# A change to a kernel

A Trainium2 kernel in raw Bass. Each change is traced through the code before it is run; then its result is given, and at the end why.

## The inputs

From the reference program:

~~~python
kernel_name = 'mk_gnn_preln_d2_gnn_r32_a035f3'
~~~

The reference program's inputs, by name, type and shape:

~~~text
x: float32 [50000, 128]
src: int32 [50000]
dst: int32 [50000]
edge_attr_50: float32 [50000, 50]
edge_weight: float32 [50000]
L1_gnn_We1: float32 [50, 128]
L1_gnn_be1: float32 [128]
L1_gnn_We2: float32 [128, 128]
L1_gnn_be2: float32 [128]
L1_gnn_Wn1: float32 [128, 128]
L1_gnn_bn1: float32 [128]
L1_gnn_Wn2: float32 [128, 128]
L1_gnn_bn2: float32 [128]
~~~

## The kernel

This version passes the check below. Parts that the changes do not touch are left out, as marked.

~~~python
import concourse.bass as bass
from concourse import mybir
from contextlib import ExitStack
ALU = mybir.AluOpType
ACT = mybir.ActivationFunctionType
F32 = mybir.dt.float32
F16 = mybir.dt.float16
BF16 = mybir.dt.bfloat16
I32 = mybir.dt.int32
N = 50000
D = 128
DE = 50
P = 128
Q = 32
T = N // P
TAIL = N - P * T
K = 10
NG = T // K
PAIRS = K // 2
RING = 8
ACT_K = 2
PACE = {1: 3, 2: 1}
AHEAD = {1: 4}
DEEP = 16
ZW = 132
# ... lines 26 to 28 left out
RSQRT_STEPS = 1 + 4 * NEWTON
# ... lines 30 to 34 left out
        self.eng, self.sem, self.start, self.n, self.waited = None, sem, 0, 0, waited
    def link(self, instruction, scalar=False):
        instruction.then_inc(self.sem, 1)
        self.n += 1
        self.eng.wait_ge(self.sem, self.start + self.n)
        if self.waited and scalar:
            self.eng.sem_inc(self.waited, 1)
    def enter(self, i, per_turn, first=0):
        self.before = self.start + self.n - first * per_turn
        self.start, self.n, self.per_turn = i * per_turn + self.before, 0, per_turn
    def leave(self, turns):
        assert self.n == self.per_turn, (self.n, self.per_turn)
        self.start, self.n = self.before + turns * self.per_turn, 0
def build(nc, x, src, dst, src_by_tile, dst_by_tile, attr_t, edge_weight, we1, be1, we2, be2, wn1, bn1, wn2, bn2, out):
    main = P * T
    with ExitStack() as ctx:
# ... lines 51 to 54 left out
        g_table = nc.dram_tensor("g_table", (N, D), F32).ap()
        z_table = nc.dram_tensor("z_table", (N + P, ZW), F32).ap()
        m_table = nc.dram_tensor("m_table", (N + P, D), F32).ap()
# ... lines 58 to 63 left out
        eps_d_all = sb("eps_d_all", [P, T + 1])
        ident = sb("ident", [P, P])
        before = sb("before", [P, 3 * P])
        spare_row = sb("spare_row", [P, 1])
        zeros = sb("zeros", [P, K * D])
        w1e, w2e, w1n, w2n = sb("w1e", [DE, D]), sb("w2e", [D, D]), sb("w1n", [D, D]), sb("w2n", [D, D])
        b1e, b1n = sb("b1e", [D, 1]), sb("b1n", [D, 1])
        b2e, b2n = sb("b2e", [3 * Q, D]), sb("b2n", [P, D])
# ... lines 72 to 74 left out
        steps, pool_steps = Steps(sem("dve_steps")), Steps(sem("pool_steps"), pool_waited)
# ... lines 76 to 104 left out
        ln_steps = 5 + RSQRT_STEPS
        def pairs(tiles):
            return [range(j, min(j + 2, tiles)) for j in range(0, tiles, 2)]
        def size(g):
            if isinstance(g, int) and g >= NG:
                return (1, TAIL) if g == NG else (0, 0)
            return K, P
        def node_groups(eng, group, steps=None, per_group=0):
# ... lines 113 to 123 left out
                def buf(name_, shape):
                    return stack.enter_context(nc.sbuf_tensor(name_ + name, shape, F32))
                def flag(name_):
                    return stack.enter_context(nc.semaphore(name_ + name))
# ... lines 128 to 133 left out
            def load(self, sp, g, i, b, tiles, n):
                sp.dma_start(self.rows[0:n, b, 0:tiles, :], node_rows(self.table, g, tiles)).then_inc(self.rows_in[b], 16)
# ... lines 136 to 140 left out
            def norm(self, to, b, js, n):
                for j in js:
                    at = b * K + j
                    last = nc.scalar.activation(to[0:n, b, j, :], self.rows[0:n, b, j, 0:D], ACT.Relu,
                                                scale=self.coef[0:n, 0, at:at + 1], bias=self.coef[0:n, 1, at:at + 1])
                return last
            def coefficients(self, e, steps, g, b, slot, many, tiles, n, stage="both"):
# ... lines 148 to 165 left out
                    pair_of_groups(b, 0, b, stage if b < self.ahead else "both")
# ... lines 167 to 169 left out
                        pair_of_groups(i * RING + b, i, b, "both")
# ... lines 171 to 173 left out
                    pair_of_groups(i * RING + at, i, at, "both")
# ... lines 175 to 178 left out
        def node_group_ahead(g, i, b, m):
            to = g + m, i + (b + m) // RING, (b + m) % RING, *size(g + m)
            return to if to[3] else None
        def node_rows(table, g, tiles):
            if tiles == 1:
                return table[main:N, :].rearrange("(t p) d -> p t d", t=1)
            return rows(table)[:, bass.ds(g * K, K), :]
# ... lines 186 to 188 left out
        with ExitStack() as ph:
            hot_q = ph.enter_context(nc.sbuf_tensor("hot_q", [P, 3, P, K], BF16))
            hot_r = ph.enter_context(nc.sbuf_tensor("hot_r", [P, 3, K, T + 1], BF16))
            iota_q = ph.enter_context(nc.sbuf_tensor("iota_q", [P, P, K], F16))
            q_short = ph.enter_context(nc.sbuf_tensor("q_short", [P, T + 1], F16))
            iota_r = ph.enter_context(nc.sbuf_tensor("iota_r", [P, T + 1], F16))
# ... lines 195 to 199 left out
            r_now = ph.enter_context(nc.sbuf_tensor("r_now1", [P, 3, K], F32))
            deg = ph.enter_context(nc.psum_tensor("deg", [P, 512], F32))
# ... lines 202 to 204 left out
            squares = ph.enter_context(nc.sbuf_tensor("squares", [P, ACT_K, T + 1], BF16))
# ... lines 206 to 213 left out
            def _(sp):
                sp.wait_ge(pads_set, PADS)
                for held, edges in ((src_i, src), (dst_i, dst), (ew, edge_weight)):
                    sp.dma_start(held[:, 0:T], edges[0:main].rearrange("(p t) -> p t", t=T)).then_inc(edges_in, 16)
                    sp.dma_start(held[0:TAIL, T:T + 1], edges[main:N].rearrange("(p t) -> p t", t=1)).then_inc(edges_in, 16)
# ... lines 219 to 228 left out
                for b, (table, at, n) in enumerate(((z_table, N, P // 2), (z_table, N + P // 2, P // 2),
                                                    (m_table, main, TAIL // 2), (m_table, main + TAIL // 2, TAIL // 2))):
                    sp.dma_start(table[at:at + n, :], zeros[0:n, 0:table.shape[1]]).then_inc(stored[b], 16)
                for b in range(4, RING):
                    sp.dma_start(m_table[N + b:N + b + 1, :], zeros[0:1, 0:D]).then_inc(stored[b], 16)
            @block.gpsimd
            def _(pool):
# ... lines 236 to 242 left out
                               allow_small_or_imprecise_dtypes=True).then_inc(consts_set, 1)
                nc.gpsimd.memset(zeros[:, :], 0.0).then_inc(consts_set, 1)
                nc.gpsimd.memset(before[:, :], 1.0).then_inc(consts_set, 1)
                nc.gpsimd.memset(ident[:, :], 0.0).then_inc(consts_set, 1)
                pool.wait_ge(consts_set, 6)
# ... lines 248 to 254 stand in the diff
                pool.wait_ge(weights_in, 16 * 8)
                pool_steps.link(nc.gpsimd.tensor_copy(rest[:, :], b2e[:, :]))
                for quadrant in range(3):
                    pool_steps.link(nc.gpsimd.tensor_copy(b2e_terms[:, 0:D], rest[:, :]))
                    for at in range(quadrant + 1, 3):
# ... lines 260 to 267 left out
            def _(dve):
                steps.eng = dve
                steps.link(nc.vector.memset(first_rows[:, :], 0.0))
                for at in range(0, 3 * Q, Q):
                    nc.vector.memset(first_rows[at:at + 1, :], 1.0).then_inc(rows_set, 1)
# ... lines 273 to 294 left out
                with dve.Fori(0, NG // 3) as i:
                    for b in range(3):
# ... lines 297 to 303 left out
                        for j in range(K - ACT_K):
                            last = nc.vector.tensor_scalar(hot_r[:, b, j, :], iota_r[:, :], r_now[:, b, j:j + 1], None,
# ... lines 306 to 344 left out
            def _(act):
                act.wait_ge(consts_set, CONSTS)
                with act.Fori(0, NG // 3) as i:
                    for b in range(3):
                        g = i * 3 + b
                        act.wait_ge(r_ready, g + 1)
                        for m in range(ACT_K):
                            at = K - ACT_K + m
                            last = nc.scalar.activation(squares[:, m, :], iota_r[:, :], ACT.Square,
# ... lines 354 to 359 left out
        with ExitStack() as ph:
            def buf(name, shape, dt=F32):
                return ph.enter_context(nc.sbuf_tensor(name, shape, dt))
            def flag(name):
                return ph.enter_context(nc.semaphore(name))
# ... lines 365 to 371 left out
            def _(sp):
                def group(g, i, b, tiles, n):
                    sp.wait_ge(z_ready, g + 1)
                    if to := node_group_ahead(g, i, b, RING):
                        nodes_1.load(sp, *to)
                    sp.dma_start(node_rows(g_table, g, tiles), gt[0:n, b, 0:tiles, :]).then_inc(stored[b], 16)
                    sp.dma_start(node_rows(z_table[0:N, :], g, tiles), zt[0:n, b, 0:tiles, :]).then_inc(stored[b], 16)
# ... lines 379 to 386 left out
            def _(dve):
# ... lines 388 to 390 left out
                def group(g, i, b, tiles, n):
                    if to := node_group_ahead(g, i, b, AHEAD[1]):
                        nodes_1.stats(dve, *to[:3], range(to[3]), to[4]).then_inc(nodes_1.stats_ready, 1)
                    dve.wait_ge(stored[b], i * 32 + 16)
                    nc.vector.tensor_copy(zt[0:n, b, 0:tiles, D], d_all[0:n, bass.ds(g * K, tiles)])
                    steps.link(nc.vector.tensor_copy(s_now[0:n, b, 0:tiles], s_all[0:n, bass.ds(g * K, tiles)]))
                    dve.wait_ge(g_ready, g + 1)
                    for j in range(tiles):
                        last = nc.vector.scalar_tensor_tensor(
                            out=zt[0:n, b, j, 0:D], in0=xt[0:n, b, j, :], scalar=s_now[0:n, b, j:j + 1],
                            in1=gt[0:n, b, j, :], op0=ALU.mult, op1=ALU.add)
                    last.then_inc(z_ready, 1)
# ... lines 403 to 407 left out
            def _(act):
                def group(g, i, b, tiles, n):
                    act.wait_ge(nodes_1.coef_ready, g + 1)
                    act.wait_ge(stored[b], i * 32 + 16)
                    nodes_1.norm(gt, b, range(tiles), n).then_inc(g_ready, 1)
                node_groups(act, group)
        def edge_layer(layer):
            mlp = layer == 2
# ... lines 416 to 418 left out
            with ExitStack() as ph:
                def buf(name, shape, dt=F32):
                    return ph.enter_context(nc.sbuf_tensor(f"{name}_{layer}", shape, dt))
                def bank(name):
                    return ph.enter_context(nc.psum_tensor(f"{name}_{layer}", [P, 2 * P], F32))
                def flag(name):
                    return ph.enter_context(nc.semaphore(f"{name}_{layer}"))
                got = buf("got", [P, 2, K, width])
                sums = buf("sums", [P, 2, K, sum_width])
# ... lines 428 to 434 stand in the diff
                pair_sums = [bank(f"pair_sums{b}") for b in range(2)]
                indices_staged = flag("indices_staged")
                spread_in = [flag(f"spread_in{b}") for b in range(2)]
                look = 2 if mlp else 1
                gathered = [[flag(f"gathered{b}_{k}") for k in range(1 if mlp else PAIRS)] for b in range(2)]
                compared = flag("compared")
                rows_picked = flag("rows_picked")
                summed = flag("summed")
                sums_ready = flag("sums_ready")
                sums_added = flag("sums_added")
                added = flag("added")
                waited = flag("waited")
                if mlp:
                    ea = buf("ea", [DE, 2, K * P])
                    hidden = buf("hidden", [P, 2, 2 * P])
                    normed = buf("normed", [P, 2, K, D])
                    message = buf("message", [P, 2, 2, D])
                    st, small = buf("st", [P, 2 * K, 6]), buf("small", [P, 4, 2 * K])
                    coef, eps_d = buf("coef", [P, 2, 2, 2 * K]), buf("eps_d", [P, 2 * K])
                    zr, un = buf("zr", [P, 2, K, ZW]), buf("un", [P, 2, K, D])
# ... lines 455 to 460 stand in the diff
                    ea_in = [flag(f"ea_in{b}") for b in range(2)]
                    hid_summed = flag("hid_summed")
                    hid_ready = flag("hid_ready")
# ... lines 464 to 484 stand in the diff
                        return (1, TAIL) if g == NG else (0, 0)
                    return K, P
                def pair_ahead(g, i, b, k, m):
# ... lines 488 to 493 stand in the diff
                        def edges(k, pair):
                            return (slice(2 * k * P, 2 * k * P + len(pair) * n),
                                    bass.ds(g * (K * P) + 2 * k * P, len(pair) * n))
                        for k, pair in enumerate(pairs(tiles)):
                            held, at = edges(k, pair)
                            sp.wait_ge(added, g * PAIRS + (k + PACE[layer]))
                            sp.sem_inc(waited, 1)
                            sp.wait_ge(compared, g * PAIRS + (k + 1))
                            sp.sem_inc(waited, 1)
                            sp.dma_start(spread[:, b, held],
                                         keys_by_tile[at].partition_broadcast(P)).then_inc(spread_in[b], 16)
                            if not mlp and tiles == K:
                                sp.dma_start(rows(m_table)[:, bass.ds(g * K + 2 * k, 2), :],
# ... lines 507 to 515 stand in the diff
                                held, at = edges(k, pair)
# ... lines 517 to 534 stand in the diff
                    pool.sem_inc(added, 3 * PAIRS - 1)
                    at = N + (P // 2 if mlp else 0)
                    pool.dma_start(m_table[at:at + P // 2, :], zeros[0:P // 2, 0:D]).then_inc(sums_added, 16)
                    def gather(b, j, n):
                        got_in = gathered[b][0 if mlp else j // 2]
# ... lines 540 to 542 left out
                    def group(g, i, b, tiles, n):
                        ahead, ahead_n = size(g + look)
                        to = b if mlp else 1 - b
                        for k, pair in enumerate(pairs(tiles)):
                            if k == 0 and ahead:
# ... lines 548 to 550 left out
                                else:
                                    pool.wait_ge(summed, g * PAIRS + (PAIRS + 1))
                                pool.sem_inc(waited, 1)
# ... lines 554 to 556 left out
                            pool.wait_ge(sums_added, (g * PAIRS + k) * 32 + 16)
                            pool.sem_inc(added, 1)
                            if k == 0:
                                pool.wait_ge(rows_picked, g + 1)
                            pool.wait_ge(sums_ready, g * PAIRS + (k + 3))
                            pool.sem_inc(waited, 1)
                            for j in pair:
                                pool.indirect_dma_start(
                                    sums_table[:, :], bass.IndirectOffsetOnAxis(sums_at[0:n, b, j:j + 1], axis=0),
                                    sums[0:n, b, j, :], None, compute_op=ALU.add).then_inc(sums_added, 16)
# ... lines 567 to 571 left out
                    pool.wait_ge(sums_added, 16 * (T + 2))
                @block.vector
                def _(dve):
                    steps.eng = dve
# ... lines 576 to 581 stand in the diff
                    def stage_keys(g, i, b, tiles, n):
                        cols = bass.ds(g * K, tiles)
                        if not mlp:
                            nc.vector.tensor_copy(weight[0:n, b, 0:tiles], ew[0:n, cols])
                        steps.link(nc.vector.tensor_copy(key[0:n, b, 0:tiles], key_f[0:n, cols]))
                        dve.wait_ge(spread_in[b], i * 16 * PAIRS + 16 * len(pairs(tiles)))
                        dve.wait_ge(summed, g * PAIRS + 1)
                    def compare(g, b, k, tiles, n):
                        dve.wait_ge(compared, g * PAIRS + (k + PAIRS))
                        for m, j in enumerate(pairs(tiles)[k]):
                            others = n if tiles == 1 else (m + 1) * P
# ... lines 593 to 605 stand in the diff
                    def pick_rows(g, b, tiles, n):
                        dve.wait_ge(compared, g * PAIRS + (len(pairs(tiles)) + PAIRS + 1))
# ... lines 608 to 623 stand in the diff
                            last = nc.vector.bn_stats(st[0:n, j, :], got[0:n, b, j, 0:D])
                        steps.link(last)
                        layernorm_coefficients(nc.vector, steps, n, both, eps_d[0:n, 0:both], None, st, small,
# ... lines 627 to 640 stand in the diff
                            dve.wait_ge(normed_ready, g + 1)
                        dve.wait_ge(filter_ready, p + 3)
                        dve.wait_ge(summed, p + PAIRS)
                        nc.vector.tensor_tensor(
                            message[0:n, (b + k) % 2, 0:len(pair), :], normed[0:n, b, pair[0]:pair[-1] + 1, :],
                            filter_p[(b + k) % 2][0:n, 0:len(pair) * D].rearrange("p (j d) -> p j d", d=D),
                            ALU.mult).then_inc(message_ready, 1)
                    def group(g, i, b, tiles, n):
                        nxt, nxt_n = size(g + 1)
                        if size(g + 2)[0]:
                            if not mlp:
                                for got_in in gathered[b]:
                                    dve.wait_ge(got_in, i * 32 + 32)
                            stage_indices(g + 2, b, *size(g + 2))
                        if nxt:
                            dve.wait_ge(rows_picked, g + 1)
                            stage_keys(g + 1, i + b, 1 - b, nxt, nxt_n)
                        for k in range(PAIRS):
                            if mlp and k < len(pairs(tiles)):
# ... lines 660 to 665 stand in the diff
                                norm(g + 1, i + b, 1 - b, nxt, nxt_n)
                        if nxt:
                            pick_rows(g + 1, 1 - b, nxt, nxt_n)
                    for g in range(2):
                        stage_indices(g, g, K, P)
                    stage_keys(0, 0, 0, K, P)
                    for k in range(PAIRS):
# ... lines 673 to 685 stand in the diff
                        for b in range(2):
# ... lines 687 to 704 stand in the diff
                        act.wait_ge(hid_summed, p + (PAIRS + 2))
                        act.wait_ge(filter_ready, p + 1)
                        nc.scalar.activation(hidden[:, (b + k) % 2, 0:len(pair) * n],
                                             hidden_p[(b + k) % 2][:, 0:len(pair) * n], ACT.Silu,
                                             bias=b1e[:, 0:1]).then_inc(hid_ready, 1)
                    def group(g, i, b, tiles, n):
                        for k, pair in enumerate(pairs(tiles)):
                            p = g * PAIRS + k
# ... lines 713 to 729 stand in the diff
                    pe.sem_inc(summed, PAIRS + 1)
# ... lines 731 to 736 stand in the diff
                        pe.wait_ge(hid_ready, p + 1)
                        cols = len(pair) * n
                        nc.tensor.matmul(hidden_p[(b + k) % 2][:, 0:cols], w1e[:, :],
                                         ea[:, b, 2 * k * P:2 * k * P + cols],
                                         start=True, stop=True).then_inc(hid_summed, 1)
                    def make_filter(p, g, i, b, k, pair, n):
                        bank_ = filter_p[(b + k) % 2]
                        pe.wait_ge(message_ready, p + 1)
                        nc.tensor.matmul(bank_[0:n, 0:len(pair) * D], first_rows[:, 0:n], b2e_terms[:, 0:len(pair) * D],
                                         start=True, stop=False, skip_group_check=True)
                        pe.wait_ge(hid_ready, p + 3)
                        for m in range(len(pair)):
                            last = nc.tensor.matmul(bank_[0:n, m * D:(m + 1) * D],
                                                    hidden[:, (b + k) % 2, m * n:(m + 1) * n], w2e[:, :],
                                                    start=False, stop=(m == len(pair) - 1), skip_group_check=True)
                        last.then_inc(filter_ready, 1)
# ... lines 753 to 771 stand in the diff
                                nc.tensor.matmul(bank_[:, 0:D], same_[:, P:2 * P], data[1], start=False, stop=True)
                                last = nc.tensor.matmul(bank_[:, D:2 * D], same_[:, 2 * P:3 * P], data[1],
                                                        start=True, stop=True)
                            last.then_inc(summed, 1)
# ... lines 776 to 782 left out
        uo = sb("uo", [P, DEEP, K, D])
        u_in = [sem(f"u_in{slot}") for slot in range(DEEP)]
        edge_layer(2)
        with ExitStack() as ph:
            def buf(name, shape, dt=F32):
                return ph.enter_context(nc.sbuf_tensor(name, shape, dt))
            def flag(name):
                return ph.enter_context(nc.semaphore(name))
# ... lines 791 to 900 stand in the diff
                            last = nc.tensor.matmul(bank_[0:n, m * D:(m + 1) * D],
                                                    hidden[:, (b + k) % 2, m * n:(m + 1) * n], w2n[:, :],
# ... lines 903 to 910 stand in the diff
def kernel(**inputs):
    import numpy as np
    import concourse.bacc as bacc
    from concourse.bass_utils import run_bass_kernel_spmd
# ... lines 915 to 930 left out
~~~

## The check

Each version is built for the chip and then run in the instruction-level simulator with its race detector on. The run must end, and the outputs must be finite and agree with the reference within bounds. A version can fail by a data race, a semaphore race, a deadlock, NaN or inf, wrong values, a read of memory that it has not written, or a refusal by the build. The simulator fills memory that was never written with NaN and refuses most reads of bytes that still belong to an earlier tile.

## Change 1, to the kernel above

~~~diff
--- before.py
+++ after.py
@@ -248,7 +248,7 @@
                 nc.gpsimd.affine_select(out=ident[:, :], in_=ident[:, :], compare_op=ALU.not_equal, fill=1.0, base=0,
                                         pattern=[[-1, P]], channel_multiplier=1).then_inc(consts_set, 1)
                 for at in (0, 2 * P):
-                    nc.gpsimd.affine_select(out=before[:, at:at + P], in_=before[:, at:at + P], compare_op=ALU.is_gt,
+                    nc.gpsimd.affine_select(out=before[:, at:at + P], in_=before[:, at:at + P], compare_op=ALU.is_ge,
                                             fill=0.0, base=0, pattern=[[-1, P]],
                                             channel_multiplier=1).then_inc(consts_set, 1)
                 pool_steps.eng = pool
@@ -428,7 +428,6 @@
                 spread = buf("spread", [P, 2, K * P], I32)
                 same = buf("same", [P, 2, PAIRS, 3 * P])
                 dup = buf("dup", [P, K])
-                junk = buf("junk", [P, 2, 3 * P], BF16)
                 gather_at, sums_at = buf("gather_at", [P, 2, K], I32), buf("sums_at", [P, 2, K], I32)
                 key, weight = buf("key", [P, 2, K]), buf("weight", [P, 2, K])
                 detour = buf("detour", [P, K])
@@ -455,6 +454,10 @@
                     r_now = buf("r_now", [P, 2, K])
                     rows_in = [flag(f"rows_in{b}") for b in range(2)]
                     u_normed, u_ready = flag("u_normed"), flag("u_ready")
+                    un_p = [bank(f"un_p{k}") for k in range(PAIRS)]
+                    turned_sums = buf("turned_sums", [P, 2, 2 * P])
+                    weighed_p = [bank(f"weighed_p{b}") for b in range(2)]
+                    turned_ready, weighed = flag("turned_ready"), flag("weighed")
                     u_stored = [flag(f"u_stored{b}") for b in range(2)]
                     hidden_p = [bank(f"hidden_p{b}") for b in range(2)]
                     filter_p = [bank(f"filter_p{b}") for b in range(2)]
@@ -464,21 +467,22 @@
                     filter_ready, message_ready = flag("filter_ready"), flag("message_ready")
                     coef_ready, normed_ready = flag("coef_ready"), flag("normed_ready")
                 else:
+                    junk = buf("junk", [P, 2, 3 * P], BF16)
                     cleared, fill_set = flag("cleared"), flag("fill_set")
                 block = ph.enter_context(nc.Block())
                 def pairs(tiles):
                     return [range(j, min(j + 2, tiles)) for j in range(0, tiles, 2)]
-                def groups(eng, group, per_turn=None, first=0):
+                def groups(eng, group, per_turn=None, first=0, last=NG // 2 - 1):
                     for g in range(2 * first):
                         group(g, g // 2, g % 2, K, P)
-                    with eng.Fori(first, NG // 2 - 1) as i:
+                    with eng.Fori(first, last) as i:
                         if per_turn is not None:
                             steps.enter(i, per_turn)
                         for b in range(2):
                             group(i * 2 + b, i, b, K, P)
                     if per_turn is not None:
-                        steps.leave(NG // 2 - 1)
-                    for g in range(NG - 3, NG + 1):
+                        steps.leave(last)
+                    for g in range(2 * last, NG + 1):
                         group(g, g // 2, g % 2, *size(g))
                 def size(g):
                     if isinstance(g, int) and g >= NG:
@@ -488,6 +492,12 @@
                     g, i, b, k = (g + 1, i + b, 1 - b, k + m - PAIRS) if k + m >= PAIRS else (g, i, b, k + m)
                     tiles, n = size(g)
                     return (g * PAIRS + k, g, i, b, k, pairs(tiles)[k], n) if k < len(pairs(tiles)) else None
+                def keep_u(sp, g, b):
+                    if isinstance(g, int) and NG - DEEP <= g < NG:
+                        sp.dma_start(uo[:, g - (NG - DEEP), :, :], un[:, b, :, :]).then_inc(u_stored[b], 16)
+                    else:
+                        tiles, n = size(g)
+                        sp.dma_start(node_rows(g_table, g, tiles), un[0:n, b, 0:tiles, :]).then_inc(u_stored[b], 16)
                 @block.sync
                 def _(sp):
                     def group(g, i, b, tiles, n):
@@ -507,9 +517,9 @@
                                              zeros[:, 0:2 * D].rearrange("p (k d) -> p k d", d=D)).then_inc(cleared, 16)
                         if mlp:
                             if not isinstance(g, int) or g >= 2:
-                                sp.wait_ge(u_ready, g - 1)
+                                sp.wait_ge(u_ready, g)
                                 sp.sem_inc(waited, 1)
-                                sp.dma_start(node_rows(g_table, g - 2, K), un[:, b, :, :]).then_inc(u_stored[b], 16)
+                                keep_u(sp, g - 2, b)
                             sp.dma_start(zr[0:n, b, 0:tiles, :], node_rows(z_table[0:N, :], g, tiles)
                                          ).then_inc(rows_in[b], 16)
                             for k, pair in enumerate(pairs(tiles)):
@@ -517,18 +527,15 @@
                                 sp.wait_ge(hid_summed, g * PAIRS + (k + 1))
                                 sp.sem_inc(waited, 1)
                                 sp.dma_start(ea[:, b, held], attr_t[:, at]).then_inc(ea_in[b], 16)
-                    groups(sp, group, first=1 if mlp else 0)
                     if mlp:
+                        groups(sp, group, first=1, last=(NG - DEEP) // 2)
                         for g in (NG - 1, NG):
-                            sp.wait_ge(u_ready, g + 1)
-                            n = size(g)[1]
-                            sp.dma_start(node_rows(g_table, g, size(g)[0]), un[0:n, g % 2, 0:size(g)[0], :]
-                                         ).then_inc(u_stored[g % 2], 16)
+                            sp.wait_ge(u_ready, g + 2)
+                            keep_u(sp, g, g % 2)
                         for b in range(2):
                             sp.wait_ge(u_stored[b], 16 + 16 * len(range(b, NG + 1, 2)))
-                        for slot in range(DEEP):
-                            sp.dma_start(uo[:, slot, :, :], node_rows(g_table, slot, K)).then_inc(u_in[slot], 16)
                     else:
+                        groups(sp, group)
                         sp.wait_ge(cleared, 16 * NG * PAIRS)
                 @block.gpsimd
                 def _(pool):
@@ -576,6 +583,7 @@
                     dve.sem_inc(compared, PAIRS + 1)
                     if mlp:
                         dve.sem_inc(message_ready, 2)
+                        dve.sem_inc(u_ready, 1)
                     def stage_indices(g, b, tiles, n):
                         nc.vector.tensor_copy(gather_at[0:n, b, 0:tiles],
                                               gather_i[0:n, bass.ds(g * K, tiles)]).then_inc(indices_staged, 1)
@@ -593,13 +601,13 @@
                             at = m * P
                             mine, theirs = key[0:n, b, j:j + 1], spread[0:n, b, 2 * k * P:2 * k * P + others]
                             if mlp:
-                                nc.vector.tensor_scalar(same[0:n, b, k, at:at + others], theirs, mine, None,
-                                                        ALU.is_equal)
+                                marks = same[0:n, b, k, at:at + others]
                             else:
+                                marks = junk[0:n, (b + k) % 2, at:at + others]
                                 nc.vector.tensor_scalar(same[0:n, b, k, at:at + others], theirs, mine,
                                                         weight[0:n, b, j:j + 1], ALU.is_equal, ALU.mult)
                             last = nc.vector.scalar_tensor_tensor(
-                                out=junk[0:n, (b + k) % 2, at:at + others], in0=theirs, scalar=mine,
+                                out=marks, in0=theirs, scalar=mine,
                                 in1=before[0:n, at:at + others], op0=ALU.is_equal, op1=ALU.mult,
                                 accum_out=dup[0:n, j:j + 1])
                         last.then_inc(compared, 1)
@@ -608,16 +616,17 @@
                         mine, many, way = key[0:n, b, 0:tiles], dup[0:n, 0:tiles], detour[0:n, 0:tiles]
                         steps.link(nc.vector.tensor_scalar(way, mine, -1.0, spare_row[0:n, :], ALU.mult, ALU.add))
                         steps.link(nc.vector.scalar_tensor_tensor(out=way, in0=many, scalar=1.0, in1=way,
-                                                                  op0=ALU.min, op1=ALU.mult))
+                                                                  op0=ALU.is_gt, op1=ALU.mult))
                         dve.wait_ge(added, g * PAIRS + 2 * PAIRS)
                         nc.vector.tensor_tensor(sums_at[0:n, b, 0:tiles], mine, way, ALU.add).then_inc(rows_picked, 1)
-                    def norm(g, i, b, tiles, n):
-                        both = 2 * tiles
+                    def node_stats(g, i, b, tiles, n):
                         dve.wait_ge(rows_in[b], i * 16 + 16)
                         for j in range(tiles):
                             nc.vector.bn_stats(st[0:n, tiles + j, :], zr[0:n, b, j, 0:D])
-                        nc.vector.tensor_copy(eps_d[0:n, tiles:both], eps_d_all[0:n, bass.ds(g * K, tiles)])
+                        nc.vector.tensor_copy(eps_d[0:n, tiles:2 * tiles], eps_d_all[0:n, bass.ds(g * K, tiles)])
                         nc.vector.tensor_copy(r_now[0:n, b, 0:tiles], r_all[0:n, bass.ds(g * K, tiles)])
+                    def norm(g, i, b, tiles, n):
+                        both = 2 * tiles
                         dve.wait_ge(gathered[b][0], i * 16 * K + 16 * tiles)
                         nc.vector.tensor_scalar(eps_d[0:n, 0:tiles], got[0:n, b, 0:tiles, D], EPS, None, ALU.mult)
                         for j in range(tiles):
@@ -627,14 +636,12 @@
                                                coef[:, b, 0, :], coef[:, b, 1, :]).then_inc(coef_ready, 1)
                     def skip_part(g, i, b, tiles, n):
                         dve.wait_ge(u_normed, g + 1)
-                        here = un[0:n, b, 0:tiles, :]
+                        dve.wait_ge(u_stored[b], i * 16 + 16)
                         for j in range(tiles):
                             last = nc.vector.scalar_tensor_tensor(
                                 out=un[0:n, b, j, :], in0=zr[0:n, b, j, 0:D], scalar=r_now[0:n, b, j:j + 1],
-                                in1=un[0:n, b, j, :], op0=ALU.mult, op1=ALU.add)
-                        steps.link(last)
-                        nc.vector.tensor_tensor(here, here, b2n[0:n, :].unsqueeze(1).to_broadcast([n, tiles, D]),
-                                                ALU.add).then_inc(u_ready, 1)
+                                in1=un_p[j // 2][0:n, j % 2 * D:j % 2 * D + D], op0=ALU.mult, op1=ALU.add)
+                        last.then_inc(u_ready, 1)
                     def send(g, b, k, pair, n):
                         p = g * PAIRS + k
                         if k == 0:
@@ -660,6 +667,8 @@
                                 send(g, b, k, pairs(tiles)[k], n)
                             if k < len(pairs(nxt)):
                                 compare(g + 1, 1 - b, k, nxt, nxt_n)
+                            if mlp and nxt and k == 0:
+                                node_stats(g + 1, i + b, 1 - b, nxt, nxt_n)
                             if mlp and k == 1:
                                 skip_part(g, i, b, tiles, n)
                             if mlp and nxt and k == 2:
@@ -673,13 +682,15 @@
                         compare(0, 0, k, K, P)
                     pick_rows(0, 0, K, P)
                     if mlp:
+                        node_stats(0, 0, 0, K, P)
                         norm(0, 0, 0, K, P)
-                    groups(dve, group, 2 * (3 + (2 + ln_steps if mlp else 0)))
+                    groups(dve, group, 2 * (3 + (1 + ln_steps if mlp else 0)))
                 @block.scalar
                 def _(act):
                     act.sem_inc(sums_ready, 2)
                     if mlp:
                         act.sem_inc(hid_ready, 2)
+                        act.sem_inc(turned_ready, 2)
                         for b in range(2):
                             act.sem_inc(u_stored[b], 16)
                     else:
@@ -687,18 +698,19 @@
                             nc.scalar.activation(sums[:, b, :, D:ZW], zeros[:, 0:K * (ZW - D)].rearrange(
                                 "p (k d) -> p k d", k=K), ACT.Copy).then_inc(fill_set, 1)
                         act.wait_ge(fill_set, 2)
-                    def norm(g, i, b, tiles, n):
+                    def norm(g, b, tiles, n):
                         act.wait_ge(coef_ready, g + 1)
                         for j in range(tiles):
                             last = nc.scalar.activation(
                                 normed[0:n, b, j, :], got[0:n, b, j, 0:D], ACT.Relu,
                                 scale=coef[0:n, b, 0, j:j + 1], bias=coef[0:n, b, 1, j:j + 1])
                         last.then_inc(normed_ready, 1)
-                        act.wait_ge(u_stored[b], i * 16 + 16)
+                    def node_norm(g, b, tiles, n):
+                        act.wait_ge(u_ready, g + 1)
                         for j in range(tiles):
                             at = tiles + j
                             last = nc.scalar.activation(
-                                un[0:n, b, j, :], zr[0:n, b, j, 0:D], ACT.Relu,
+                                un_p[j // 2][0:n, j % 2 * D:j % 2 * D + D], zr[0:n, b, j, 0:D], ACT.Relu,
                                 scale=coef[0:n, b, 0, at:at + 1], bias=coef[0:n, b, 1, at:at + 1])
                         last.then_inc(u_normed, 1)
                     def hide(p, g, i, b, k, pair, n):
@@ -713,17 +725,27 @@
                             if mlp and (to := pair_ahead(g, i, b, k, 2)):
                                 hide(*to)
                             act.wait_ge(summed, p + (PAIRS + 2))
+                            if mlp:
+                                act.wait_ge(weighed, p + 1)
+                                nc.scalar.activation(
+                                    turned_sums[:, (b + k) % 2, 0:len(pair) * n],
+                                    pair_sums[(b + k) % 2][:, 0:len(pair) * n], ACT.Copy).then_inc(turned_ready, 1)
+                                act.wait_ge(weighed, p + 3)
+                            done = (weighed_p if mlp else pair_sums)[(b + k) % 2]
                             act.wait_ge(added, p + (PAIRS + 1))
                             nc.scalar.activation(
                                 sums[0:n, b, pair[0]:pair[-1] + 1, 0:D],
-                                pair_sums[(b + k) % 2][0:n, 0:len(pair) * D].rearrange("p (j d) -> p j d", d=D),
+                                done[0:n, 0:len(pair) * D].rearrange("p (j d) -> p j d", d=D),
                                 ACT.Copy).then_inc(sums_ready, 1)
                             if mlp and k == 3 and size(g + 1)[0]:
-                                norm(g + 1, i + b, 1 - b, *size(g + 1))
+                                norm(g + 1, 1 - b, *size(g + 1))
+                            if mlp and k == 4 and size(g + 1)[0]:
+                                node_norm(g + 1, 1 - b, *size(g + 1))
                     if mlp:
                         hide(*pair_ahead(0, 0, 0, 0, 0))
                         hide(*pair_ahead(0, 0, 0, 0, 1))
-                        norm(0, 0, 0, K, P)
+                        norm(0, 0, K, P)
+                        node_norm(0, 0, K, P)
                     groups(act, group)
                 @block.tensor
                 def _(pe):
@@ -731,6 +753,7 @@
                     if mlp:
                         pe.sem_inc(hid_summed, PAIRS + 1)
                         pe.sem_inc(filter_ready, 2)
+                        pe.sem_inc(weighed, 2)
                     def hide(p, g, i, b, k, pair, n):
                         if k == 0:
                             pe.wait_ge(ea_in[b], i * 16 * PAIRS + 16 * len(pairs(size(g)[0])))
@@ -753,19 +776,33 @@
                     def group(g, i, b, tiles, n):
                         for k, pair in enumerate(pairs(tiles)):
                             p = g * PAIRS + k
+                            bank_, same_ = pair_sums[(b + k) % 2], same[0:n, b, k, :]
                             if mlp:
                                 if to := pair_ahead(g, i, b, k, 2):
                                     hide(*to)
+                                pe.wait_ge(message_ready, p + 3)
+                                data = [message[0:n, (b + k) % 2, m, :] for m in range(len(pair))]
+                                pe.wait_ge(compared, p + (PAIRS + 2))
+                                pe.wait_ge(turned_ready, p + 1)
+                                if len(pair) == 2:
+                                    nc.tensor.matmul(bank_[:, 0:2 * P], data[1], same_[:, P:3 * P],
+                                                     start=True, stop=False, skip_group_check=True)
+                                nc.tensor.matmul(bank_[:, 0:n], data[0], same_[:, 0:n], start=(len(pair) == 1),
+                                                 stop=True, skip_group_check=True).then_inc(summed, 1)
                                 if to := pair_ahead(g, i, b, k, 1):
                                     make_filter(*to)
-                                pe.wait_ge(message_ready, p + 3)
-                                data = [message[0:n, (b + k) % 2, m, :] for m in range(len(pair))]
-                            else:
-                                pe.wait_ge(gathered[b][k], i * 32 + 16 * len(pair))
-                                data = [got[0:n, b, j, :] for j in pair]
+                                pe.wait_ge(turned_ready, p + 3)
+                                pe.wait_ge(sums_ready, p + 1)
+                                for m in range(len(pair)):
+                                    last = nc.tensor.matmul(weighed_p[(b + k) % 2][0:n, m * D:(m + 1) * D],
+                                                            turned_sums[:, (b + k) % 2, m * n:(m + 1) * n], w1n[:, :],
+                                                            start=True, stop=True)
+                                last.then_inc(weighed, 1)
+                                continue
+                            pe.wait_ge(gathered[b][k], i * 32 + 16 * len(pair))
+                            data = [got[0:n, b, j, :] for j in pair]
                             pe.wait_ge(compared, p + (PAIRS + 2))
                             pe.wait_ge(sums_ready, p + 1)
-                            bank_, same_ = pair_sums[(b + k) % 2], same[0:n, b, k, :]
                             last = nc.tensor.matmul(bank_[0:n, 0:D], same_[:, 0:n], data[0],
                                                     start=True, stop=(len(pair) == 1))
                             if len(pair) == 2:
@@ -791,110 +828,100 @@
             def banks(name):
                 return [ph.enter_context(nc.psum_tensor(f"{name}{b}", [P, 2 * P], F32)) for b in range(2)]
             mn = buf("mn", [P, RING, K, D])
-            mt, hidden = buf("mt", [P, 2, 2 * P]), buf("hidden5", [P, 2, 2 * P])
-            mt_p, hidden_p, out_p = banks("mt_p"), banks("hidden5_p"), banks("out_p")
+            hidden = buf("hidden5", [P, 2, 2 * P])
+            mt_p, out_p = banks("mt_p"), banks("out_p")
             sums_in = [flag(f"sums_in{b}") for b in range(RING)]
             rows_out = [flag(f"rows_out{slot}") for slot in range(DEEP)]
-            out_ready = flag("out_ready")
-            turned, mt_ready = flag("turned"), flag("mt_ready")
-            hid_summed, hid_ready = flag("hid5_summed"), flag("hid5_ready")
+            biased, out_ready = flag("biased"), flag("out_ready")
+            turned, hid_ready = flag("turned"), flag("hid5_ready")
             branch_summed, branch_added = flag("branch_summed"), flag("branch_added")
             block = ph.enter_context(nc.Block())
-            def pair_ahead(g, i, b, k, m):
+            turns = [*range(NG - DEEP, NG), *range(NG - DEEP), NG]
+            def pair_ahead(c, i, b, k, m):
                 if k + m >= PAIRS:
-                    g, i, b, k = g + 1, i + (b + 1) // DEEP, (b + 1) % DEEP, k + m - PAIRS
+                    c, i, b, k = c + 1, i + (b + 1) // DEEP, (b + 1) % DEEP, k + m - PAIRS
                 else:
                     k = k + m
-                tiles, n = size(g)
-                return (g * PAIRS + k, i, b, k, pairs(tiles)[k], n) if k < len(pairs(tiles)) else None
+                tiles, n = size(c)
+                return (c * PAIRS + k, i, b, k, pairs(tiles)[k], n) if k < len(pairs(tiles)) else None
             def deep_groups(eng, group):
                 with eng.Fori(0, NG // DEEP) as i:
                     for b in range(DEEP):
                         group(i * DEEP + b, i, b, K, P)
-                for g in range(NG // DEEP * DEEP, NG + 1):
-                    group(g, g // DEEP, g % DEEP, *size(g))
+                for c in range(NG // DEEP * DEEP, NG + 1):
+                    group(c, c // DEEP, c % DEEP, *size(c))
             @block.sync
             def _(sp):
-                def load(g):
-                    tiles, n = size(g)
-                    sp.dma_start(mn[0:n, g % RING, 0:tiles, :], node_rows(m_table[0:N, :], g, tiles)
-                                 ).then_inc(sums_in[g % RING], 16)
-                for g in range(RING):
-                    load(g)
-                for g in range(NG + 1):
-                    tiles, n = size(g)
-                    sp.wait_ge(out_ready, g + 1)
-                    if g + RING <= NG:
-                        load(g + RING)
-                    sp.dma_start(node_rows(out, g, tiles), uo[0:n, g % DEEP, 0:tiles, :]).then_inc(rows_out[g % DEEP], 16)
-                    before_, to = g - 2, g - 2 + DEEP
+                def load(c):
+                    tiles, n = size(c)
+                    sp.dma_start(mn[0:n, c % RING, 0:tiles, :], node_rows(m_table[0:N, :], turns[c], tiles)
+                                 ).then_inc(sums_in[c % RING], 16)
+                for c in range(RING):
+                    load(c)
+                for c in range(NG + 1):
+                    tiles, n = size(c)
+                    sp.wait_ge(out_ready, c + 1)
+                    if c + RING <= NG:
+                        load(c + RING)
+                    sp.dma_start(node_rows(out, turns[c], tiles), uo[0:n, c % DEEP, 0:tiles, :]
+                                 ).then_inc(rows_out[c % DEEP], 16)
+                    before_, to = c - 2, c - 2 + DEEP
                     if before_ >= 0 and to <= NG:
                         tiles, n = size(to)
                         sp.wait_ge(rows_out[to % DEEP], 16 * (before_ // DEEP + 1))
-                        sp.dma_start(uo[0:n, to % DEEP, 0:tiles, :], node_rows(g_table, to, tiles)
+                        sp.dma_start(uo[0:n, to % DEEP, 0:tiles, :], node_rows(g_table, turns[to], tiles)
                                      ).then_inc(u_in[to % DEEP], 16)
                 for slot in range(DEEP):
                     sp.wait_ge(rows_out[slot], 16 * len(range(slot, NG + 1, DEEP)))
             @block.vector
             def _(dve):
-                def group(g, i, b, tiles, n):
+                def add_bias(c, i, b, tiles, n):
                     dve.wait_ge(u_in[b], i * 16 + 16)
+                    here = uo[0:n, b, 0:tiles, :]
+                    nc.vector.tensor_tensor(here, here, b2n[0:n, :].unsqueeze(1).to_broadcast([n, tiles, D]),
+                                            ALU.add).then_inc(biased, 1)
+                def group(c, i, b, tiles, n):
+                    if size(c + 1)[0]:
+                        add_bias(c + 1, i + (b + 1) // DEEP, (b + 1) % DEEP, *size(c + 1))
+                    dve.wait_ge(biased, c + 1)
                     for k, js in enumerate(pairs(tiles)):
                         here = uo[0:n, b, js[0]:js[-1] + 1, :]
-                        dve.wait_ge(branch_summed, g * PAIRS + (k + 3))
-                        last = nc.vector.tensor_tensor(here, out_p[(b + k) % 2][0:n, 0:len(js) * D].rearrange(
+                        dve.wait_ge(branch_summed, c * PAIRS + (k + 3))
+                        nc.vector.tensor_tensor(here, out_p[(b + k) % 2][0:n, 0:len(js) * D].rearrange(
                             "p (j d) -> p j d", d=D), here, ALU.add).then_inc(branch_added, 1)
-                    dve.wait_ge(branch_added, g * PAIRS + (len(pairs(tiles)) + 2))
+                    dve.wait_ge(branch_added, c * PAIRS + (len(pairs(tiles)) + 2))
                     dve.sem_inc(out_ready, 1)
                 dve.sem_inc(branch_added, 2)
+                add_bias(0, 0, 0, K, P)
                 deep_groups(dve, group)
             @block.scalar
             def _(act):
                 act.sem_inc(hid_ready, 2)
-                def turn(p, i, b, k, js, n):
+                def hide(p, i, b, k, js, n):
                     act.wait_ge(turned, p + 1)
-                    act.wait_ge(hid_summed, p + 1)
-                    nc.scalar.activation(mt[:, (b + k) % 2, 0:len(js) * n], mt_p[(b + k) % 2][:, 0:len(js) * n],
-                                         ACT.Copy).then_inc(mt_ready, 1)
-                def hide(p, i, b, k, js, n):
-                    act.wait_ge(hid_summed, p + 3)
                     act.wait_ge(branch_summed, p + 1)
-                    nc.scalar.activation(hidden[:, (b + k) % 2, 0:len(js) * n], hidden_p[(b + k) % 2][:, 0:len(js) * n],
+                    nc.scalar.activation(hidden[:, (b + k) % 2, 0:len(js) * n], mt_p[(b + k) % 2][:, 0:len(js) * n],
                                          ACT.Silu, bias=b1n[:, 0:1]).then_inc(hid_ready, 1)
-                def group(g, i, b, tiles, n):
+                def group(c, i, b, tiles, n):
                     for k in range(len(pairs(tiles))):
-                        if to := pair_ahead(g, i, b, k, 2):
-                            turn(*to)
-                        if to := pair_ahead(g, i, b, k, 1):
-                            hide(*to)
-                turn(*pair_ahead(0, 0, 0, 0, 0))
-                turn(*pair_ahead(0, 0, 0, 0, 1))
-                hide(*pair_ahead(0, 0, 0, 0, 0))
+                        hide(*pair_ahead(c, i, b, k, 0))
                 deep_groups(act, group)
             @block.tensor
             def _(pe):
-                pe.sem_inc(hid_summed, 2)
                 pe.sem_inc(branch_summed, 2)
                 def turn(p, i, b, k, js, n):
                     if k == 0:
                         pe.wait_ge(sums_in[b % RING], i * (16 * DEEP // RING) + 16 * (b // RING + 1))
+                    pe.wait_ge(hid_ready, p + 1)
                     for m, j in enumerate(js):
                         last = nc.tensor.transpose(mt_p[(b + k) % 2][:, m * n:(m + 1) * n], mn[0:n, b % RING, j, :],
                                                    ident[0:n, 0:n])
                     last.then_inc(turned, 1)
-                def hide(p, i, b, k, js, n):
-                    pe.wait_ge(mt_ready, p + 1)
-                    pe.wait_ge(hid_ready, p + 1)
-                    nc.tensor.matmul(hidden_p[(b + k) % 2][:, 0:len(js) * n], w1n[:, :],
-                                     mt[:, (b + k) % 2, 0:len(js) * n],
-                                     start=True, stop=True).then_inc(hid_summed, 1)
-                def group(g, i, b, tiles, n):
+                def group(c, i, b, tiles, n):
                     for k, js in enumerate(pairs(tiles)):
-                        p, bank_ = g * PAIRS + k, out_p[(b + k) % 2]
-                        if to := pair_ahead(g, i, b, k, 2):
+                        p, bank_ = c * PAIRS + k, out_p[(b + k) % 2]
+                        if to := pair_ahead(c, i, b, k, 1):
                             turn(*to)
-                        if to := pair_ahead(g, i, b, k, 1):
-                            hide(*to)
                         pe.wait_ge(branch_added, p + 1)
                         pe.wait_ge(hid_ready, p + 3)
                         for m in range(len(js)):
@@ -903,8 +930,6 @@
                                                     start=True, stop=True)
                         last.then_inc(branch_summed, 1)
                 turn(*pair_ahead(0, 0, 0, 0, 0))
-                turn(*pair_ahead(0, 0, 0, 0, 1))
-                hide(*pair_ahead(0, 0, 0, 0, 0))
                 deep_groups(pe, group)
 INPUTS = ["x", "src", "dst", "src_by_tile", "dst_by_tile", "attr_t", "edge_weight", "L1_gnn_We1", "L1_gnn_be1",
           "L1_gnn_We2", "L1_gnn_be2", "L1_gnn_Wn1", "L1_gnn_bn1", "L1_gnn_Wn2", "L1_gnn_bn2"]
~~~

### Trace

1. The diff, hunk by hunk.
   - `before`: the two triangles change from `is_gt` to `is_ge`.
   - `junk` moves to the layer-1 branch. Layer 2 gains `un_p` (5 PSUM tensors), `weighed_p` (2), SBUF `turned_sums`, and flags `turned_ready` and `weighed`.
   - `groups` gains `last`. `keep_u` stores a group either into `uo` or into `g_table`.
   - sync: the waits on `u_ready` rise by one, the store becomes `keep_u`, and the loop that filled `uo` and incremented `u_in` is removed.
   - vector: `u_ready` starts at 1, `marks` replaces a `tensor_scalar`, `is_gt` replaces `min`, `node_stats` is split from `norm`, and `skip_part` reads `un_p`.
   - scalar: `turned_ready` starts at 2, `norm` is split, and `turned_sums` is filled.
   - tensor: sums are formed transposed, then multiplied by `w1n`.
   - last phase: order `turns`, `add_bias` with `biased`; `mt` and `hidden_p` go away, with `mt_ready` and `hid_summed`.

2. Triangles. Does the new mask keep the totals? With `channel_multiplier=1` and `pattern=[[-1, P]]`, entry (p, j) stays where p >= j. A row's `dup` now counts itself, so `ALU.is_gt` against 1.0 marks rows with an earlier equal key. Before, the strict count capped at 1 marked the same rows. In layer 2 column j of `same` collects rows p >= j with equal key, so the first occurrence holds the full sum and every later one is sent to its spare row. For the second tile, `before[P:2P]` is all ones and adds its rows to tile 0's columns. The algebra holds.

3. Transposed sums. `matmul(bank_[:, 0:2 * P], data[1], same_[:, P:3 * P], start=True, stop=False` writes 256 columns, and the second matmul adds `data[0]` onto columns 0:128 with `start=False`. For the tail, n = 80 and `len(pair) == 1`, so the only matmul has `start=True`. Then `turned_sums` as lhsT times `w1n` gives rows of sums times `w1n`. Multiplying before the scatter is linear, so the last phase may drop its own `w1n` product. Shapes agree.

4. Do tensor and scalar lock each other over a pair? Take p = 0. PE waits `message_ready` >= 3 (starts at 2), `compared` >= 7, `turned_ready` >= 1 (starts at 2), then increments `summed` from 6 to 7. ACT waits `summed` >= 7 and `weighed` >= 1 (starts at 2), copies, and takes `turned_ready` to 3. PE waits for 3 and `sums_ready` >= 1, then takes `weighed` to 3, which ACT awaits. `make_filter(1)` between them needs `message_ready` >= 2 and `hid_ready` >= 4, given by the two `hide` calls before the loop. No cycle here. At p = 2, `turned_ready` >= 3 orders the overwriting of `pair_sums[0]` after its copy, and `sums_ready` >= 3 protects `weighed_p[0]`.

5. Node part. `node_norm(0)` waits `u_ready` >= 1, met by `dve.sem_inc(u_ready, 1)`. `skip_part(0)` waits `u_normed` >= 1 and `u_stored[0]` >= 16, met by the initial 16. For g = 1, ACT waits `u_ready` >= 2, which follows the read of `un_p` by `skip_part(0)`. SP at g = 2 waits `u_ready` >= 2, so `un` of group 0 is complete. `skip_part(2)` has i = 1 and waits `u_stored[0]` >= 32, after that store. The links per group drop from 2 to 1 beside the layernorm ones, matching `1 + ln_steps`.

6. Which groups land in `uo`? NG = 390 // 10 = 39 and DEEP = 16. On SP, `last` = 23 // 2 = 11, so the Fori runs i = 1 to 10 and the Python part starts at g = 22. `keep_u` gets g - 2; 20, 21, 22 go to `g_table`, and 23 to 38 go to `uo` slots 0 to 15. Group 39 goes to `g_table`. `turns` puts 23..38 first, then 0..22, then 39. Slot and group agree, and `u_stored` is awaited at the end for every store.

7. Who tells the last phase that slots 0 to 15 are full? The increments in `keep_u` go to `u_stored[b]`, for both destinations. The removed lines were `sp.dma_start(uo[:, slot, :, :], node_rows(g_table, slot, K)).then_inc(u_in[slot], 16)`. The consumer still says `dve.wait_ge(u_in[b], i * 16 + 16)`, now in `add_bias`. For c = 0, that is `u_in[0]` >= 16.

8. Other sources of `u_in`: the sole printed increment left is `.then_inc(u_in[to % DEEP], 16)` in the last phase's SP loop. It runs for `before_ = c - 2 >= 0`, first at c = 2 with to = 16, slot 0. SP reaches it only past `sp.wait_ge(out_ready, c + 1)`, which at c = 0 needs `out_ready` >= 1. The semaphores are created right before `edge_layer(2)`, so the unprinted lines that run ahead of that point cannot raise them.

9. Following the vector engine: `add_bias(0, 0, 0, K, P)` stands before `deep_groups(dve, group)` and waits for 16 on a semaphore at 0. `out_ready` comes only from `dve.sem_inc(out_ready, 1)` later in that stream. So SP waits on DVE at c = 0, and DVE waits on an increment SP would issue at c = 2. No data values or timing break this ring. Even with a first pass through, slot 0 at i = 1 would wait for 32 while only one reload had been counted.

10. PSUM space: layer 2 now holds 2 `pair_sums`, 5 `un_p`, 2 `weighed_p`, 2 `hidden_p` and 2 `filter_p`, 13 tensors of 256 fp32, 1 KiB each. That is 13 KiB of 16 KiB if packed, but more than the 8 banks the Trainium skill's PSUM page gives if each is padded to a bank. The Trainium skill does not say how raw `psum_tensor` places a tensor of half a bank. Packed, an engine pair could meet in one bank, though the old half-bank `pair_sums` pair had that same exposure. This stays an open risk of refusal.

11. Last phase otherwise: `hide` waits `turned` >= p + 1 and reads `mt_p`; `turn` waits `hid_ready` >= p + 1 with start 2, so pair p - 2 was read. Bias uses a link through `biased`, and `dve.wait_ge(biased, c + 1)` orders the read. These counts close, but nothing reaches the output adds.

12. Ranking: the missing first `u_in` increments stop the vector engine on every schedule at the start of the last phase. The bank count could refuse the build earlier, but rests on a placement that is not shown. The forecast is a hang on `u_in[0]`.

Verdict before the run: it deadlocks (chance of passing: 4 in 100).

### Result

The version was refused by the build.

~~~text
AssertionError: ran out of PSUM while allocating tensor weighed_p1_2 (dt.float32[128, 256])
  line 954, in kernel: build(nc, *args)
  line 822, in build: edge_layer(2)
  line 459, in edge_layer: weighed_p = [bank(f"weighed_p{b}") for b in range(2)]
  line 423, in bank: return ph.enter_context(nc.psum_tensor(f"{name}_{layer}", [P, 2 * P], F32))
~~~

## Trying a fix

PSUM ran out at `weighed_p1_2`. Before it come `pair_sums` (2), `un_p` (5) and `weighed_p0`: eight tensors of 1 KiB. The ninth fails, so each takes a whole one of the eight banks, which settles the risk in step 10. With `hidden_p` and `filter_p` the layer asks for 13. The added `un_p` line set it off. The four matmul pairs need all eight banks, whereas ScalarE can write `un` in SBUF directly. The repair must then free `un` before that write: the `u_stored[b]` wait moves into `node_stats`, which `coef_ready` orders before ScalarE. Steps 7 to 9 also stand: slots 0 to 15 need their first 16 on `u_in`, supplied after both `u_stored` waits.

~~~diff
--- before.py
+++ after.py
@@ -455,5 +455,4 @@
                     rows_in = [flag(f"rows_in{b}") for b in range(2)]
                     u_normed, u_ready = flag("u_normed"), flag("u_ready")
-                    un_p = [bank(f"un_p{k}") for k in range(PAIRS)]
                     turned_sums = buf("turned_sums", [P, 2, 2 * P])
                     weighed_p = [bank(f"weighed_p{b}") for b in range(2)]
@@ -535,4 +534,6 @@
                         for b in range(2):
                             sp.wait_ge(u_stored[b], 16 + 16 * len(range(b, NG + 1, 2)))
+                        for slot in range(DEEP):
+                            sp.sem_inc(u_in[slot], 16)
                     else:
                         groups(sp, group)
@@ -621,4 +622,5 @@
                         nc.vector.tensor_tensor(sums_at[0:n, b, 0:tiles], mine, way, ALU.add).then_inc(rows_picked, 1)
                     def node_stats(g, i, b, tiles, n):
+                        dve.wait_ge(u_stored[b], i * 16 + 16)
                         dve.wait_ge(rows_in[b], i * 16 + 16)
                         for j in range(tiles):
@@ -637,9 +639,8 @@
                     def skip_part(g, i, b, tiles, n):
                         dve.wait_ge(u_normed, g + 1)
-                        dve.wait_ge(u_stored[b], i * 16 + 16)
                         for j in range(tiles):
                             last = nc.vector.scalar_tensor_tensor(
                                 out=un[0:n, b, j, :], in0=zr[0:n, b, j, 0:D], scalar=r_now[0:n, b, j:j + 1],
-                                in1=un_p[j // 2][0:n, j % 2 * D:j % 2 * D + D], op0=ALU.mult, op1=ALU.add)
+                                in1=un[0:n, b, j, :], op0=ALU.mult, op1=ALU.add)
                         last.then_inc(u_ready, 1)
                     def send(g, b, k, pair, n):
@@ -711,5 +712,5 @@
                             at = tiles + j
                             last = nc.scalar.activation(
-                                un_p[j // 2][0:n, j % 2 * D:j % 2 * D + D], zr[0:n, b, j, 0:D], ACT.Relu,
+                                un[0:n, b, j, :], zr[0:n, b, j, 0:D], ACT.Relu,
                                 scale=coef[0:n, b, 0, at:at + 1], bias=coef[0:n, b, 1, at:at + 1])
                         last.then_inc(u_normed, 1)
~~~

Eight banks remain and fit exactly, with no SBUF added. SP issues the store of group g - 1 before the `zr` load of g + 1, which `node_stats` awaits anyway, so the moved wait should close no ring. Each `u_in` gets 16 once the stores have landed, and reloads supply later multiples. The main risk is a race or a wrong value in the transposed sums, which the refusal kept from running. Chance of passing: 80 in 100.

The patched version passed the check.

The run confirms that the layer fits in PSUM and that both mends together pass; it tested neither alone, and the patched version was not run on a chip. The patch cures the shortage but gives up the separate `un_p` staging: the old store of `un` must land before `node_stats`, not just before `skip_part`. The `u_ready` wait in `node_norm` guarded `un_p` and now orders more than `un` needs.

## Why change 1 failed

The Trainium skill's PSUM page gives eight 2 KiB banks per partition. That each raw tensor takes a whole one, even at 1 KiB, is inferred from where the allocation stopped. Before the change the layer held `pair_sums`, `hidden_p` and `filter_p`, two each, so six banks, and the ReLU result went to `un` in SBUF.

The second fault has its own rule: a semaphore whose waits count the first fill needs an increment for that fill, whichever code now makes it. The removed SP loop had supplied it for `u_in`.

On a chip. The build refuses this version, so no program exists and nothing reaches a chip.

The trace in hindsight. Step 10 counted the 13 tensors and the eight banks rightly, then left the matter an "open risk of refusal", and step 12 ranked the hang first. On packing, step 10 remarked that "the old half-bank `pair_sums` pair had that same exposure".

That remark held a hint against packing. In the earlier passing kernel TensorE may write one `pair_sums` tensor while ScalarE reads the other; their waits order only reuse of the same one. Packed into one bank, the two accesses could collide there. The printed check does not say that it tests for this, so its pass is only a hint that each tensor has its own bank. The helper is also named `bank`. With one bank per tensor, thirteen against eight is a certain refusal, and a build failure comes before any hang, so the ranking in step 12 and the verdict of a deadlock were wrong.

The hang of steps 7 to 9 was never run by itself, because the build refused first. The patched version supplies the missing first 16 with `sp.sem_inc(u_in[slot], 16)` for all 16 slots, and the later reload brings slot 0 to 32.

To carry over. When a change adds raw PSUM tensors, count at least one whole 2 KiB bank for each live tensor, even one of 1 KiB, against the eight banks, and rank an overflow ahead of any run-time fault.
